# A change to a kernel

A Trainium2 kernel in raw Bass. Each change is traced through the code before it is run; then its result is given, and at the end why.

## The inputs

From the reference program:

~~~python
kernel_name = 'mk_flamingo_gated_d4_seqx_r8_bd17b5'
~~~

The reference program's inputs, by name, type and shape:

~~~text
x: float32 [32, 128, 128]
ctx_1024: float32 [32, 77, 128]
mask_BxSxS2_if1: int32 [32, 128, 77]
g_xattn: float32 [4]
g_ffn: float32 [4]
L0_xattn_W: float32 [128, 256]
L0_xattn_b: float32 [128]
L0_ffn_w_gate: float32 [384, 128]
L0_ffn_w_up: float32 [384, 128]
L0_ffn_w_down: float32 [128, 384]
L1_xattn_in_proj_weight: float32 [384, 128]
L1_xattn_in_proj_bias: float32 [384]
L1_xattn_out_w: float32 [128, 128]
L1_xattn_out_b: float32 [128]
L1_ffn_Wp: float32 [128, 128]
L1_ffn_sim_matrix: float32 [8, 128]
L1_ffn_temperature: float32 []
L1_ffn_W1: float32 [8, 128, 512]
L1_ffn_b1: float32 [8, 512]
L1_ffn_W2: float32 [8, 512, 128]
L1_ffn_b2: float32 [8, 128]
L2_xattn_Wq: float32 [128, 128]
L2_xattn_Wkv: float32 [128, 256]
L2_xattn_Wproj: float32 [128, 128]
L2_xattn_q_gamma: float32 [8]
L2_xattn_k_gamma: float32 [8]
L2_ffn_W1: float32 [128, 512]
L2_ffn_b1: float32 [512]
L2_ffn_quantum_phases: float32 [512]
L2_ffn_quantum_weights_real: float32 [512]
L2_ffn_quantum_weights_imag: float32 [512]
L2_ffn_W2: float32 [512, 128]
L2_ffn_b2: float32 [128]
L3_xattn_Wq: float32 [128, 128]
L3_xattn_Wk: float32 [128, 128]
L3_xattn_Wv: float32 [128, 128]
L3_xattn_Wo: float32 [128, 128]
L3_xattn_bo: float32 [128]
L3_ffn_gate_w: float32 [16, 128]
L3_ffn_Wg: float32 [16, 512, 128]
L3_ffn_Wu: float32 [16, 512, 128]
L3_ffn_Wd: float32 [16, 128, 512]
L3_ffn_Sg: float32 [256, 128]
L3_ffn_Su: float32 [256, 128]
L3_ffn_Sd: float32 [128, 256]
~~~

## The kernel

This version passes the check below. Parts that the changes do not touch are left out, as marked.

~~~python
from contextlib import ExitStack
import concourse.bass as bass
from concourse import mybir
F32 = mybir.dt.float32
BF16 = mybir.dt.bfloat16
I32 = mybir.dt.int32
I16 = mybir.dt.int16
ALU = mybir.AluOpType
ACT = mybir.ActivationFunctionType
X = mybir.AxisListType.X
RMAX = bass.bass_isa.ReduceOp.max
P = 128
D = 128
NT = 32
# ... lines 15 to 34 left out
    def one(self, name):
        self.made.append(self.nc.alloc_semaphore(f"{self.stage}_{name}"))
        return self.made[-1]
# ... lines 38 to 380 left out
def attention(nc, t, d, layer, gate_at, bias_v=False, bias_out=False, masked=False):
    AHEAD = 4
# ... lines 383 to 624 left out
def quantised_ffn(nc, t, d, gate_at, later):
# ... lines 626 to 628 left out
    W = C * BLK
# ... lines 630 to 641 left out
        after = Norm(nc, ctx, t, "l0f_after", Sems(nc, ctx, "l0f_after"), two_blocks(t["stage"]), ("pool", "pool", "pool", "act"), bank=4, chunks=(TB,) * NBLK, like=norm)
# ... lines 643 to 1093 left out
        one, two = t["hots"]
# ... lines 1095 to 1126 left out
def token_layer(nc, u, d, E, K, gate_at, out):
    STEPS, HIGH = 15, 8
    C = 2
    G = TB
# ... lines 1131 to 1136 left out
    W, R, AHEAD = 3, 4, 4
# ... lines 1138 to 1140 left out
    with ExitStack() as ctx:
# ... lines 1142 to 1154 left out
        row_came = [s.one(f"row_came{p}") for p in range(R)]
# ... lines 1156 to 1182 left out
        xg, xgT, gx = sbs("xg", [P, TB, D + E], R), up_sb, ga
# ... lines 1184 to 1224 left out
        def _(pool):
# ... lines 1226 to 1251 left out
            def spot(g, i):
                return bass.IndirectOffsetOnAxis(ap=u["slots"][:, g * TB + i:g * TB + i + 1], axis=0)
            def load_rows(g):
                for i in range(TB):
                    pool.indirect_dma_start(out=xg[g % R][:, i, :], out_offset=None, in_=u["rows"], in_offset=spot(g, i)).then_inc(row_came[g % R], 16)
            def add_rows(g):
                for i in range(TB):
                    pool.indirect_dma_start(out=out_rows, out_offset=spot(g, i), in_=y[g % 2][:, i, :], in_offset=None, compute_op=ALU.add).then_inc(y_added, 16)
# ... lines 1260 to 1262 left out
            for g in range(R):
# ... lines 1264 to 1268 left out
            for g in range(E):
# ... lines 1270 to 1273 left out
                if g + R < E:
                    pool.wait_ge(taken, g + R + 1)
                pause()
                pool.wait_ge(pool_step, R + g + 1)
                add_rows(g)
                if g + R < E:
                    load_rows(g + R)
# ... lines 1281 to 1340 left out
        def _(pe):
# ... lines 1342 to 1403 left out
            def turn_rows(g):
                pe.wait_ge(row_came[g % R], 16 * TB * (g // R + 1))
                if g >= 1:
                    pe.wait_ge(row_kept, g)
                for i in range(TB):
                    ins = pe.transpose(ps[:, 6, i * P:(i + 1) * P], xg[g % R][:, i, 0:D], ident[:])
# ... lines 1410 to 1456 left out
        def _(v):
# ... lines 1458 to 1545 left out
            def weigh(g):
# ... lines 1547 to 1549 left out
                v.scalar_tensor_tensor(y[g % 2], ps[:, 4 + g % 2, :].rearrange("p (i d) -> p i d", d=D), gate,
                                       xg[g % R][:, :, D + g:D + g + 1].broadcast_to([P, TB, D]), ALU.mult, ALU.mult).then_inc(y_ready, 1)
# ... lines 1552 to 1585 left out
def slot_lists(nc, u, stage, E, NG, two_choices):
    G = u["G"]
# ... lines 1588 to 1592 left out
    with ExitStack() as ctx:
# ... lines 1594 to 1621 left out
        W = E * NT
# ... lines 1623 to 1673 left out
        def _(v):
# ... lines 1675 to 1686 left out
            if two_choices:
# ... lines 1688 to 1691 left out
                v.tensor_copy(u["dest"][:], lo[:])
# ... lines 1693 to 1722 left out
def chosen_experts(nc, u, d, stage, E, NG, C):
    G = u["G"]
    GS = G * P
    W = 3
# ... lines 1727 to 1730 left out
    with ExitStack() as ctx:
# ... lines 1732 to 1746 left out
        def _(pool):
            pool.memset(zero[:], 0.0).then_inc(load_step, 1)
            for g in range(NG):
# ... lines 1750 to 1754 left out
                for i in range(G):
                    pool.indirect_dma_start(out=xg[r][:, i, :], out_offset=None, in_=u["rows"],
                                            in_offset=bass.IndirectOffsetOnAxis(ap=u["slots"][:, g * G + i:g * G + i + 1], axis=0)).then_inc(x_came[r], 16)
        @block.sync
        def _(sp):
            def load(g):
                r = g % W
                e = sp.value_load(u["expert_of"][0:1, g:g + 1], min_val=0, max_val=E - 1)
                src = d[f"{stage}_W"][bass.ds(e, 1), :, :].rearrange("e p n -> (e p) n")
# ... lines 1764 to 1795 left out
            def up(g):
                pe.wait_ge(x_kept, g + 1)
                pe.wait_ge(up_came[g % W], 16 * (g // W + 1))
                for c in range(C):
                    if g >= 1:
                        pe.wait_ge(acted, C * (g - 1) + c + 1)
                    pe.matmul(ps[:, c, 0:GS], wu[g % W][:, c * P:(c + 1) * P], xgT[g % 2][:], start=True, stop=True).then_inc(made, 1)
            def down(g):
                pe.wait_ge(acted, C * (g + 1))
                pe.wait_ge(down_came[g % W], 16 * (g // W + 1))
                if g >= 2:
                    pe.wait_ge(y_ready, g - 1)
                for i in range(G):
                    for c in range(C):
                        ins = pe.matmul(ps[:, 4 + g % 2, i * P:(i + 1) * P], h[g % 2][:, c, i * P:(i + 1) * P], wd[g % W][:, c * P:(c + 1) * P],
                                        start=(c == 0), stop=(c == C - 1))
                ins.then_inc(down_made, 1)
            turn(0)
            for g in range(NG):
                up(g)
                if g + 1 < NG:
                    turn(g + 1)
                if g >= 1:
                    down(g - 1)
            down(NG - 1)
        @block.scalar
        def _(sc):
            def keep(g):
                sc.wait_ge(x_turned, g + 1)
                if g >= 2:
                    sc.wait_ge(made, C * (g - 1))
                sc.activation(xgT[g % 2][:], ps[:, 6 + g % 2, 0:GS], ACT.Copy).then_inc(x_kept, 1)
            def gelu(g, c):
                sc.wait_ge(made, C * g + c + 1)
                if c == 0:
                    sc.wait_ge(down_came[g % W], 16 * (g // W + 1))
                    if g >= 2:
                        sc.wait_ge(down_made, g - 1)
                sc.activation(h[g % 2][:, c, :], ps[:, c, 0:GS], ACT.Gelu, bias=wd[g % W][:, C * P + c:C * P + c + 1]).then_inc(acted, 1)
            sc.activation(warm[:], u["eps"][:], ACT.Gelu).then_inc(table_in, 1)
            keep(0)
            for g in range(NG):
                for c in range(C):
                    gelu(g, c)
                if g + 1 < NG:
                    keep(g + 1)
        @block.vector
        def _(v):
            def mask(c):
                p, n = c % 2, c * MT
                v.wait_ge(m_came[p], 16 * (c // 2 + 1))
                if c >= 2:
                    v.wait_ge(m_used[p], 2 * (c // 2))
                v.tensor_scalar(nonzero[p][:], u["maski"][p][:], 0.0, None, ALU.not_equal).then_inc(m_tested[p], 1)
                v.wait_ge(m_tested[p], c // 2 + 1)
                v.tensor_reduce(u["row_any"][:, n:n + MT], nonzero[p][:].rearrange("p (n k) -> p n k", k=KEYS), X, ALU.max).then_inc(m_used[p], 1)
                v.tensor_scalar(u["maskall"][:, n * KEYS:(n + MT) * KEYS], nonzero[p][:], -1.0, -NEG * float(HD) ** 0.5, ALU.add,
                                ALU.mult).then_inc(m_used[p], 1)
            for g in range(NG):
                if g - 1 in MASK_AT:
                    mask(MASK_AT[g - 1])
                v.wait_ge(down_made, g + 1)
                if g >= W:
                    v.wait_ge(y_stored[g % W], 16 * (g // W))
                b2 = wd[g % W][:, C * P + C:C * P + C + D]
                v.tensor_tensor(y[g % W][:], ps[:, 4 + g % 2, 0:GS].rearrange("p (i d) -> p i d", d=D),
                                b2.unsqueeze(1).broadcast_to([P, G, D]), ALU.add).then_inc(y_ready, 1)
def combine_project(nc, t, d, layer, later):
    KB = 352
    NK = NT * KEYS // KB
    R = 8
    with ExitStack() as ctx:
        s = Sems(nc, ctx, layer + "c")
        loads, halved, added, stat, var_ready, rooted, recip, scaled, normed, turned, kept = (
            s.one("loads"), s.one("halved"), s.one("added"), s.one("stat"), s.one("var_ready"), s.one("rooted"), s.one("recip"),
            s.one("scaled"), s.one("normed"), s.one("turned"), s.one("kept"))
        q_made, q_squared, q_summed, q_rooted, q_inverted, q_normed, q_turned, q_kept = (
            s.one("q_made"), s.one("q_squared"), s.one("q_summed"), s.one("q_rooted"), s.one("q_inverted"), s.one("q_normed"),
            s.one("q_turned"), s.one("q_kept"))
        k_made, k_squared, k_kept, k_summed, k_rooted, k_inverted, k_spread, k_normed, v_made, v_kept = (
# ... lines 1876 to 1882 stand in the diff
            return [ctx.enter_context(nc.sbuf_tensor(f"{layer}_c_{name}{p}", shape, F32)) for p in range(n)]
        yg, xn, qsq, qn = sbs("yg", [P, 2, D], R), sbs("xn", [P, BLK], 2), sbs("qsq", [P, BLK], 2), sbs("qn", [P, BLK], 2)
        st, mv, rstd, shift = sbs("st", [P, NT, 6], 1)[0], sbs("mv", [P, NT, 2], 1)[0], sbs("rstd", [P, NT], 1)[0], sbs("shift", [P, NT], 1)[0]
        qsum, ksq, kroot = sbs("qsum", [P, NT, HEADS], 1)[0], sbs("ksq", [P, KB], 2), sbs("kroot", [P, KB], 1)[0]
        zero, for_load = (sbs(n, [P, 1], 1)[0] for n in ("zero", "for_load"))
        to_heads, to_features = t["to_heads"], t["to_features"]
        gamma_q, gamma_k = t["cols"][:, 0:1], t["cols"][:, 1:2]
        block = ctx.enter_context(nc.Block())
        tiles = lambda b: range(b * TB, (b + 1) * TB)
        at = lambda b: slice(b * TB, (b + 1) * TB)
        cols = lambda n: slice(n * P, (n + 1) * P)
        @block.sync
        def _(sp):
            sp.dma_start(w[:, 0:512], d[f"{layer}_W"]).then_inc(loads, 16)
            sp.dma_start(t["cols"][:, 0:2], d[f"{layer}_gamma"]).then_inc(loads, 16)
            sp.dma_start(t["w_later"][:], d[f"{later}_W"]).then_inc(w_later, 16)
        @block.gpsimd
        def _(pool):
            pool.memset(zero[:], 0.0).then_inc(load_step, 1)
# ... lines 1902 to 1912 stand in the diff
            def key(c):
                if c >= 1:
                    pe.wait_ge(k_kept, c)
                pe.matmul(ps[:, 6, 0:KB], w[:, 128:256], t["ctxT"][:, c * KB:(c + 1) * KB], start=True, stop=True).then_inc(k_made, 1)
            def key_sum(c):
                pe.wait_ge(k_squared, c + 1)
                first = P - HEADS - HEADS * c
                pe.matmul(ps[:, 7, 0:KB], to_heads[:, first:first + P], ksq[c % 2][:], start=(c == 0), stop=(c == NK - 1)).then_inc(k_summed, 1)
            def key_spread(c):
                if c == 0:
                    pe.wait_ge(k_inverted, 1)
                if c >= 2:
                    pe.wait_ge(k_normed, c - 1)
                pe.matmul(ps[:, 6 + c % 2, 0:KB], to_features[:, c, :], kroot[:], start=True, stop=True).then_inc(k_spread, 1)
            def values(b):
                if b >= 1:
                    pe.wait_ge(v_kept, b)
                for i, n in enumerate(tiles(b)):
                    ins = pe.matmul(ps[0:KEYS, 5, i * P:(i + 1) * P], t["ctxT"][:, n * KEYS:(n + 1) * KEYS], w[:, 256:384], start=True, stop=True)
                ins.then_inc(v_made, 1)
            def turn(b):
                pe.wait_ge(normed, b + 1)
                if b >= 2:
                    pe.wait_ge(kept, b - 1)
                for i in range(TB):
                    ins = pe.transpose(ps[:, b % 2, i * P:(i + 1) * P], xn[b % 2][:, i * P:(i + 1) * P], t["ident"][:])
                ins.then_inc(turned, 1)
            def query(b):
                pe.wait_ge(kept, b + 1)
                if b >= 2:
                    pe.wait_ge(q_normed, b - 1)
                for i, n in enumerate(tiles(b)):
                    ins = pe.matmul(ps[:, 2 + b % 2, i * P:(i + 1) * P], t["xnT"][:, cols(n)], w[:, 0:128], start=True, stop=True)
                ins.then_inc(q_made, 1)
            def turn_query(b):
                pe.wait_ge(q_normed, b + 1)
                if b >= 1:
                    pe.wait_ge(q_kept, b)
                for i in range(TB):
                    ins = pe.transpose(ps[:, 4, i * P:(i + 1) * P], qn[b % 2][:, i * P:(i + 1) * P], t["ident"][:])
                ins.then_inc(q_turned, 1)
            def later_key(c):
                if c == 0:
                    pe.wait_ge(w_later, 16)
                    pe.wait_ge(k_normed, NK)
                else:
                    pe.wait_ge(kl_kept, c)
                pe.matmul(ps[:, 6, 0:KB], t["w_later"][:, 128:256], t["ctxT"][:, c * KB:(c + 1) * KB], start=True, stop=True).then_inc(kl_made, 1)
            def later_values(b):
                if b >= 1:
                    pe.wait_ge(vl_kept, b)
                for i, n in enumerate(tiles(b)):
                    ins = pe.matmul(ps[0:KEYS, 7, i * P:(i + 1) * P], t["ctxT"][:, n * KEYS:(n + 1) * KEYS], t["w_later"][:, 256:384], start=True, stop=True)
                ins.then_inc(vl_made, 1)
            for c in range(NK + 1):
                if c < NK:
                    key(c)
                if c >= 1:
                    key_sum(c - 1)
            values(0)
            for c in range(NK):
                key_spread(c)
            for b in range(NBLK):
                turn(b)
                if b >= 1:
                    turn_query(b - 1)
                if b + 1 < NBLK:
                    values(b + 1)
                query(b)
                if b < NK:
                    later_key(b)
                later_values(b)
            turn_query(NBLK - 1)
        @block.scalar
        def _(sc):
            sc.wait_ge(loads, 32)
            def key(c):
                sc.wait_ge(k_made, c + 1)
                if c >= 2:
                    sc.wait_ge(k_summed, c - 1)
                sc.activation(ksq[c % 2][:], ps[:, 6, 0:KB], ACT.Square).then_inc(k_squared, 1)
                sc.activation(t["kT"][:, c * KB:(c + 1) * KB], ps[:, 6, 0:KB], ACT.Copy).then_inc(k_kept, 1)
            def values(b):
                sc.wait_ge(v_made, b + 1)
                sc.activation(t["vall"][:, b * BLK:(b + 1) * BLK], ps[0:KEYS, 5, :], ACT.Copy).then_inc(v_kept, 1)
            def root(b):
                sc.wait_ge(var_ready, TB * (b + 1))
                sc.activation(rstd[:, at(b)], mv[:, at(b), 1], ACT.Sqrt, bias=t["eps_ln"][:]).then_inc(rooted, 1)
            def centre(b):
                sc.wait_ge(scaled, b + 1)
                if b >= 2:
                    sc.wait_ge(turned, b - 1)
                for i, n in enumerate(tiles(b)):
                    ins = sc.activation(xn[b % 2][:, i * P:(i + 1) * P], t["x"][:, cols(n)], ACT.Identity, scale=rstd[:, n:n + 1], bias=shift[:, n:n + 1])
                ins.then_inc(normed, 1)
            def keep(b):
                sc.wait_ge(turned, b + 1)
                sc.activation(t["xnT"][:, b * BLK:(b + 1) * BLK], ps[:, b % 2, :], ACT.Copy).then_inc(kept, 1)
            def square(b):
                sc.wait_ge(q_made, b + 1)
                if b >= 2:
                    sc.wait_ge(q_summed, b - 1)
                sc.activation(qsq[b % 2][:], ps[:, 2 + b % 2, :], ACT.Square).then_inc(q_squared, 1)
            def root_query(b):
                sc.wait_ge(q_summed, b + 1)
                sc.activation(qsum[:, at(b), :], qsum[:, at(b), :], ACT.Sqrt, scale=1.0 / HD, bias=t["eps"][:]).then_inc(q_rooted, 1)
            def keep_query(b):
                sc.wait_ge(q_turned, b + 1)
                sc.activation(t["xnT"][:, b * BLK:(b + 1) * BLK], ps[:, 4, :], ACT.Copy, scale=gamma_q).then_inc(q_kept, 1)
            def later_key(c):
                sc.wait_ge(kl_made, c + 1)
                sc.activation(t["kT_later"][:, c * KB:(c + 1) * KB], ps[:, 6, 0:KB], ACT.Copy).then_inc(kl_kept, 1)
            def later_values(b):
                sc.wait_ge(vl_made, b + 1)
                sc.activation(t["vall_later"][:, b * BLK:(b + 1) * BLK], ps[0:KEYS, 7, :], ACT.Copy).then_inc(vl_kept, 1)
            for c in range(NK):
                key(c)
            sc.wait_ge(k_summed, NK)
            sc.activation(kroot[:], ps[:, 7, 0:KB], ACT.Sqrt, bias=t["eps"][:]).then_inc(k_rooted, 1)
            values(0)
            for b in range(NBLK):
                root(b)
                if b >= 1:
                    root_query(b - 1)
                centre(b)
                keep(b)
                if b + 1 < NBLK:
                    values(b + 1)
                square(b)
                if b >= 1:
                    keep_query(b - 1)
                if b < NK:
                    later_key(b)
                later_values(b)
            root_query(NBLK - 1)
            keep_query(NBLK - 1)
        @block.vector
        def _(v):
# ... lines 2051 to 2057 stand in the diff
                    v.wait_ge(halved, n + 1)
                    v.scalar_tensor_tensor(t["x"][:, cols(n)], yg[n % R][:, 1, :], t["share"][:, NT + n:NT + n + 1], t["x"][:, cols(n)],
                                           ALU.mult, ALU.add).then_inc(added, 1)
            def stats(b):
                for n in tiles(b):
                    v.wait_ge(added, n + 1)
                    v.bn_stats(st[:, n, :], t["x"][:, cols(n)]).then_inc(stat, 1)
                for n in tiles(b):
                    v.wait_ge(stat, n + 1)
                    v.bn_aggr(mv[:, n, :], st[:, n, :]).then_inc(var_ready, 1)
            def scales(b):
                v.wait_ge(rooted, b + 1)
                v.reciprocal(rstd[:, at(b)], rstd[:, at(b)]).then_inc(recip, 1)
                v.wait_ge(recip, b + 1)
                v.scalar_tensor_tensor(shift[:, at(b)], mv[:, at(b), 0], -1.0, rstd[:, at(b)], ALU.mult, ALU.mult).then_inc(scaled, 1)
            def sum_query(b):
                v.wait_ge(q_squared, b + 1)
                v.tensor_reduce(qsum[:, at(b), :], qsq[b % 2][:].rearrange("p (n h d) -> p n h d", h=HEADS, d=HD), X, ALU.add).then_inc(q_summed, 1)
            def norm_query(b):
                v.wait_ge(q_rooted, b + 1)
                v.reciprocal(qsum[:, at(b), :], qsum[:, at(b), :]).then_inc(q_inverted, 1)
                v.wait_ge(q_inverted, b + 1)
                if b >= 2:
                    v.wait_ge(q_turned, b - 1)
                v.tensor_tensor(qn[b % 2][:].rearrange("p (h d) -> p h d", d=HD), ps[:, 2 + b % 2, :].rearrange("p (h d) -> p h d", d=HD),
                                qsum[:, at(b), :].rearrange("p n h -> p (n h)").unsqueeze(2).broadcast_to([P, TB * HEADS, HD]), ALU.mult).then_inc(q_normed, 1)
            v.wait_ge(k_rooted, 1)
            v.reciprocal(kroot[:], kroot[:]).then_inc(k_inverted, 1)
            for c in range(NK):
                v.wait_ge(k_spread, c + 1)
                kc = t["kT"][:, c * KB:(c + 1) * KB]
                v.wait_ge(k_kept, c + 1)
                v.scalar_tensor_tensor(kc, kc, gamma_k, ps[:, 6 + c % 2, 0:KB], ALU.mult, ALU.mult).then_inc(k_normed, 1)
            for b in range(NBLK):
                add(b)
                stats(b)
                if b >= 1:
                    sum_query(b - 1)
                scales(b)
                if b >= 1:
                    norm_query(b - 1)
            sum_query(NBLK - 1)
            norm_query(NBLK - 1)
def sine_ffn(nc, t, d, stage, gate_at, w_later):
    C = 4
    K = NBLK * C
    BACK = 9
    RING = 8
    UP = 5
    with ExitStack() as ctx:
        s = Sems(nc, ctx, stage)
        norm = Norm(nc, ctx, t, stage, s, two_blocks(t["stage"]), ("pool", "pool", "pool", "pool"), bank=5, banks=1, ready=True)
        after = Norm(nc, ctx, t, stage + "_after", Sems(nc, ctx, stage + "_after"), lambda n: t["xc"][:, n * P:(n + 1) * P], ("pool", "pool", "act", "dve"),
                     ring=False, chunks=(5 * TB, TB, TB, TB), rows=t["row_any"])
        q_made, q_kept = s.one("q_made"), s.one("q_kept")
        loads, steps, phase_ready, angles, sines, amp_ready = (
            s.one("loads"), s.one("steps"), s.one("phase_ready"), s.one("angles"), s.one("sines"), s.one("amp_ready"))
        made, acted, rounded, angled, sined, combined, done_act, done_vec = (
            s.one(n) for n in ("made", "acted", "rounded", "angled", "sined", "combined", "done_act", "done_vec"))
        down_made, residual, gb_ready, biased = s.one("down_made"), s.one("residual"), s.one("gb_ready"), s.one("biased")
        ps = t["ps"]
        def sbs(name, shape, n):
            return [ctx.enter_context(nc.sbuf_tensor(f"{stage}_sb_{name}{p}", shape, F32)) for p in range(n)]
        w = sbs("w", [P, 2 * C * P + C], 1)[0]
        h, ga, sn = sbs("h", [P, C, BLK], 3), sbs("ga", [P, BLK], RING), sbs("sn", [P, BLK], C)
        b2, gb = sbs("b2", [P, D], 1)[0], sbs("gb", [P, D], 1)[0]
        inp, turns, whole, sc2, tmp = (sbs(n, [P, k * C], 1)[0] for n, k in (("inp", 4), ("turns", 2), ("whole", 2), ("sc2", 2), ("tmp", 1)))
        theta, wr, wi, b1 = (inp[:, k * C:(k + 1) * C] for k in range(4))
        block = ctx.enter_context(nc.Block())
        NCH = len(Norm.CHUNKS)
        def relu_done(k):
            return (done_act if k % 2 == 0 else done_vec), k // 2 + 1
        @block.sync
        def _(sp):
            sp.dma_start(inp[:], d["l2f_phase"]).then_inc(loads, 16)
            sp.dma_start(w[:], d[f"{stage}_W"][0, :, :]).then_inc(loads, 16)
            sp.dma_start(b2[:], d[f"{stage}_b2"].partition_broadcast(P)).then_inc(loads, 16)
        @block.tensor
        def _(pe):
            def up(k):
# ... lines 2138 to 2328 left out
def build(nc, d, out, stages=range(8)):
    with ExitStack() as ctx:
# ... lines 2331 to 2352 left out
        sb("dest", [P, 2 * NT], I32)
# ... lines 2354 to 2486 left out
~~~

## The check

Each version is built for the chip and then run in the instruction-level simulator with its race detector on. The run must end, and the outputs must be finite and agree with the reference within bounds. A version can fail by a data race, a semaphore race, a deadlock, NaN or inf, wrong values, a read of memory that it has not written, or a refusal by the build. The simulator fills memory that was never written with NaN and refuses most reads of bytes that still belong to an earlier tile.

## Change 1, to the kernel above

~~~diff
--- before.py
+++ after.py
@@ -1876,7 +1876,7 @@
             s.one("k_made"), s.one("k_squared"), s.one("k_kept"), s.one("k_summed"), s.one("k_rooted"), s.one("k_inverted"),
             s.one("k_spread"), s.one("k_normed"), s.one("v_made"), s.one("v_kept"))
         w_later, kl_made, kl_kept, vl_made, vl_kept = s.one("w_later"), s.one("kl_made"), s.one("kl_kept"), s.one("vl_made"), s.one("vl_kept")
-        came = [s.one(f"came{r}") for r in range(R)]
+        came_first, came_second = ([s.one(f"{n}{p}") for p in range(R)] for n in ("came_first", "came_second"))
         load_step = s.one("load_step")
         ps, w = t["ps"], t["wstat"]
         def sbs(name, shape, n):
@@ -1902,11 +1902,13 @@
             for n in range(NT):
                 if n >= R:
                     pool.wait_ge(added, n - R + 1)
+                if n >= 1:
+                    pool.wait_ge(came_first[(n - 1) % R], 16 * ((n - 1) // R + 1))
                 pool.wait_ge(load_step, n + 1)
                 pool.tensor_tensor(for_load[:], zero[:], zero[:], ALU.add).then_inc(load_step, 1)
                 for c in range(2):
                     pool.indirect_dma_start(out=yg[n % R][:, c, :], out_offset=None, in_=t["y_rows"],
-                                            in_offset=bass.IndirectOffsetOnAxis(ap=t["dest"][:, c * NT + n:c * NT + n + 1], axis=0)).then_inc(came[n % R], 16)
+                                            in_offset=bass.IndirectOffsetOnAxis(ap=t["dest"][:, c * NT + n:c * NT + n + 1], axis=0)).then_inc(came_second[n % R] if c else came_first[n % R], 16)
         @block.tensor
         def _(pe):
             pe.wait_ge(loads, 32)
@@ -2051,7 +2053,8 @@
             v.wait_ge(loads, 32)
             def add(b):
                 for n in tiles(b):
-                    v.wait_ge(came[n % R], 32 * (n // R + 1))
+                    v.wait_ge(came_first[n % R], 16 * (n // R + 1))
+                    v.wait_ge(came_second[n % R], 16 * (n // R + 1))
                     v.scalar_tensor_tensor(t["x"][:, cols(n)], yg[n % R][:, 0, :], t["share"][:, n:n + 1], t["x"][:, cols(n)],
                                            ALU.mult, ALU.add).then_inc(halved, 1)
                 for n in tiles(b):
~~~

### Trace

1. The hunks, in order.
 - Hunk 1 replaces the list `came` (8 semaphores) with `came_first` and `came_second` (8 each, `R = 8`), all made by `s.one`.
 - Hunk 2 adds on gpsimd, for `n >= 1`, a wait on `came_first[(n - 1) % R]` for `16 * ((n - 1) // R + 1)`. It also sends the `c = 0` gather's increment to `came_first[n % R]` and the `c = 1` gather's to `came_second[n % R]`.
 - Hunk 3 replaces the vector wait for 32 per use by two waits for 16 per use.
 - No buffer, bank, shape or index into `yg`, `dest` or `share` changes.

2. Names. `came_first, came_second = ([s.one(f"{n}{p}") for p in range(R)] for n in (...))` is a generator of two lists, unpacked in order, so the first list gets `came_first0..7`. It stands in a function body, so `s` and `R` are reached by closure. Does a use of the old `came` remain? The whole of `combine_project` is shown once the diff is put in; its two uses, the increment and the vector wait, are both rewritten. The name strings do not clash with each other or with `loads`, `halved` and the rest.

3. Semaphore count. The stage made 11 + 8 + 10 + 5 + 8 + 1 = 43; now it makes 51. The Trainium skill gives 256 per NeuronCore. The body of `Sems` that releases or clears them is left out, but `one` appends each to `self.made`, and the new ones pass through it too. How many other semaphores live at that moment is not visible; growth is 8.

4. Gpsimd, first trips. At n=0 there is no new wait; `load_step >= 1` is met by the memset, the add raises it to 2, then two gathers go to slot 0, one adding 16 to `came_first[0]`, the other 16 to `came_second[0]`. At n=1 the wait is `came_first[0] >= 16`: is its producer already issued? Yes, by the same queue in trip 0, and that gather waits on nothing later. Then `load_step >= 2`, as before. The new wait sits before the `load_step` wait, and the add that follows is still ordered behind the previous add by `pool.wait_ge(load_step, n + 1)`.

5. Gpsimd, middle and last trips. At n=8: `added >= 1`, then `came_first[7] >= 16 * (7 // 8 + 1) = 16`, the first use of slot 7. At n=9: `added >= 2`, `came_first[0] >= 16 * (8 // 8 + 1) = 32`; trip 8 issued the second use of slot 0, so 32 is reached. At n=31: `added >= 24`, `came_first[6] >= 16 * (30 // 8 + 1) = 64`, the fourth use. All targets equal the increments issued so far on that semaphore, none more.

6. Could two DMAs in flight fill one count together? The skill's DMA page warns that an intermediate count says nothing when two transfers share a semaphore. Each new semaphore now has one gather per slot use. The next gather on slot r is issued at n + 8, after `added >= n + 1`. That increment comes from the vector's second operation on tile n, which follows both arrival waits for tile n in program order. So while 16·k is being awaited only the k-th gather can be outstanding. The gpsimd wait also precedes any later increment of that semaphore, since the same queue issues it seven trips afterwards.

7. Vector side, tile 0: `came_first[0] >= 16` and `came_second[0] >= 16`, covering both halves of `yg[0]`. Tile 8: 32 and 32. Tile 31: slot 7, 64 and 64. Does the first operation, which reads only half 0, start without half 1? It waits for both, and the second operation on `yg[n % R][:, 1, :]` comes after these waits on the same queue as well as after `halved >= n + 1`. Both halves have landed before any read.

8. Refill of `yg`. Gather n overwrites slot n % 8 after `added >= n - 7`. The add of tile n-8 waited `halved >= n - 7`, so the first half's reader has completed too. No race opens on reuse.

9. Deadlock. With blocks of four tiles (`BLK` is one 512-column bank, P = 128), `add(b)` needs four arrivals before its first `added`. Gpsimd issues tiles 0 to 7 needing only its own gathers' arrivals; `add(0)` then gives `added` 4, releasing tiles 8 to 11, and `add(1)` uses 4 to 7. The vector's other waits between blocks (`rooted`, `q_squared`, `q_rooted`, `q_turned` among them) do not involve the new semaphores. The added wait closes no cycle, as a gather depends on no later gpsimd instruction.

10. Weighing. The change merely serialises each tile's gathers behind the earlier tile's first arrival, which costs time only. The riskiest access is the vector's read of `yg[n % R][:, 1, :]` under a split count; `v.wait_ge(came_second[n % R], 16 * (n // R + 1))` closes it. Remaining doubt lies in the unseen semaphore bookkeeping. The forecast is that this version passes.

Verdict before the run: it passes the check (chance of passing: 95 in 100).

### Result

The version passed the check. It also gave the right result on a Trainium2 chip.

## Why change 1 passed

A near version failed with a semaphore race:

~~~text
SemaphoreRace: Pool (I-8028) waits for semaphore $134 l2xc_came0 >= 16, which can be met by Pool (I-8023) (incremented it to 16) and also by Pool (I-8026) (incremented it to 32): on hardware the wait may pass after either.
~~~

From that version to this one:

~~~diff
--- before.py
+++ after.py
@@ -1877,5 +1877,5 @@
             s.one("k_spread"), s.one("k_normed"), s.one("v_made"), s.one("v_kept"))
         w_later, kl_made, kl_kept, vl_made, vl_kept = s.one("w_later"), s.one("kl_made"), s.one("kl_kept"), s.one("vl_made"), s.one("vl_kept")
-        came = [s.one(f"came{r}") for r in range(R)]
+        came_first, came_second = ([s.one(f"{n}{p}") for p in range(R)] for n in ("came_first", "came_second"))
         load_step = s.one("load_step")
         ps, w = t["ps"], t["wstat"]
@@ -1904,10 +1904,10 @@
                     pool.wait_ge(added, n - R + 1)
                 if n >= 1:
-                    pool.wait_ge(came[(n - 1) % R], 16 * (2 * ((n - 1) // R) + 1))
+                    pool.wait_ge(came_first[(n - 1) % R], 16 * ((n - 1) // R + 1))
                 pool.wait_ge(load_step, n + 1)
                 pool.tensor_tensor(for_load[:], zero[:], zero[:], ALU.add).then_inc(load_step, 1)
                 for c in range(2):
                     pool.indirect_dma_start(out=yg[n % R][:, c, :], out_offset=None, in_=t["y_rows"],
-                                            in_offset=bass.IndirectOffsetOnAxis(ap=t["dest"][:, c * NT + n:c * NT + n + 1], axis=0)).then_inc(came[n % R], 16)
+                                            in_offset=bass.IndirectOffsetOnAxis(ap=t["dest"][:, c * NT + n:c * NT + n + 1], axis=0)).then_inc(came_second[n % R] if c else came_first[n % R], 16)
         @block.tensor
         def _(pe):
@@ -2054,5 +2054,6 @@
             def add(b):
                 for n in tiles(b):
-                    v.wait_ge(came[n % R], 32 * (n // R + 1))
+                    v.wait_ge(came_first[n % R], 16 * (n // R + 1))
+                    v.wait_ge(came_second[n % R], 16 * (n // R + 1))
                     v.scalar_tensor_tensor(t["x"][:, cols(n)], yg[n % R][:, 0, :], t["share"][:, n:n + 1], t["x"][:, cols(n)],
                                            ALU.mult, ALU.add).then_inc(halved, 1)
~~~

The place where it could most easily break is the wait added on Pool, which awaits only the first of a tile's two gathers. In the near version both gathers of a tile raised `came[n % R]`, and Pool waited for `16 * (2 * ((n - 1) // R) + 1)`, that is 16 at n = 1. The message shows that wait on `l2xc_came0` open to two increments: I-8023 brings it to 16 and I-8026 to 32. The two are the `c = 0` and `c = 1` gathers of tile 0, since nothing else raises that semaphore before tile 8. Both are in flight, so 16 does not say which has landed.

Here `.then_inc(came_second[n % R] if c else came_first[n % R], 16)` gives each gather its own count. At n = 1 the wait `came_first[0] >= 16` can be met by one gather only. The next increment of `came_first[0]` comes from tile 8, issued later on the same queue and after `added >= 1`. The vector engine waits for both counts before reading either half of `yg`.

The rule is in the DMA skill page: when two DMAs in flight share one semaphore, a wait for the first one's count can pass before that DMA has fully landed, and the message reports such a wait.

The trace in hindsight. Step 6 decided it: one gather outstanding per semaphore, the next held back by `added >= n + 1`. Recounted, the targets 16 at n = 1 and n = 8, 32 at n = 9 and 64 at n = 31 are right, as are the 43 and 51 semaphores and the `added >= 24` wait at n = 31.

Step 6: "The next gather on slot r is issued at n + 8", then "the same queue issues it seven trips afterwards": the Pool wait for tile n stands in trip n + 1, and trip n + 8 is seven later, so this holds.

Step 3 rested on left-out `Sems` lines and on an unseen total of live semaphores; the pass settles that the build accepted the eight more.

To carry over. When a wait is added for just one of two DMAs that raise the same semaphore, check that every increment of it that the wait does not count is ordered after the wait or after the increments that the wait counts; if not, give each DMA its own semaphore.
